# A change to a kernel

A Trainium2 kernel in Tile. Each change is traced through the code before it is run; then its result is given, and at the end why.

## The kernel

This version passes the check below.

~~~python
from contextlib import ExitStack
import concourse.bass as bass
import concourse.tile as tile
from concourse import mybir
from concourse.masks import make_identity
from concourse._compat import with_exitstack
F32 = mybir.dt.float32
AF = mybir.ActivationFunctionType
ALU = mybir.AluOpType
AX = mybir.AxisListType
P = 128
B = 32
NB = P // B
EPS = 1e-5
NEG_BIG = 1e10
SLOPE = 0.2
TINY = 1e-37
G = 2
STEP = 22.4
FILL = 11.0
LEAD = 5 * (STEP - FILL)
IO = 13
class Order:
    def __init__(self):
        self.todo = []
    def at(self, place, fn, *args):
        self.todo.append((place, len(self.todo), fn, args))
    def issue(self):
        for _, _, fn, args in sorted(self.todo, key=lambda t: t[:2]):
            fn(*args)
@with_exitstack
def gat_then_hypergraph_kernel(
    ctx: ExitStack,
    tc: tile.TileContext,
    x: bass.AP,
    adj: bass.AP,
    w0: bass.AP,
    b0: bass.AP,
    a_self: bass.AP,
    a_neigh: bass.AP,
    w1t: bass.AP,
    b1: bass.AP,
    gamma: bass.AP,
    beta: bass.AP,
    w2t: bass.AP,
    b2: bass.AP,
    out: bass.AP,
):
    nc = tc.nc
    N, C, F = x.shape
    H, _, U = w0.shape
    DH = w1t.shape[1]
    KF = F // P
    KH = DH // P
    HB = H // 2
    FB = HB * U
    QH = H // 4
    E = 2 * HB
    U1 = U + 1
    const = ctx.enter_context(tc.tile_pool(name="const", bufs=1))
    io = ctx.enter_context(tc.tile_pool(name="io", bufs=IO))
    wk = ctx.enter_context(tc.tile_pool(name="wk", bufs=2))
    dr = ctx.enter_context(tc.tile_pool(name="dr", bufs=2, space=bass.MemoryType.DRAM))
    gp = ctx.enter_context(tc.tile_pool(name="gp", bufs=2))
    sm = ctx.enter_context(tc.tile_pool(name="sm", bufs=4))
    ps = ctx.enter_context(tc.tile_pool(name="ps", bufs=4, space=bass.MemoryType.PSUM))
    pa = ctx.enter_context(tc.tile_pool(name="pa", bufs=1, space=bass.MemoryType.PSUM))
    ctx.enter_context(tc.manual_schedule())
    def psum(name):
        return ps.tile([P, 512], F32, tag="ps", name=name)
    def psum4(name):
        return pa.tile([P, 4, 512], F32, tag="pa", name=name)
    ident = const.tile([P, P], F32, name="ident")
    make_identity(nc, ident)
    neghalf = const.tile([P, 1], F32, name="neghalf")
    nc.gpsimd.memset(neghalf, -0.5)
    S = [dict() for _ in range(N)]
    SP = [dict() for _ in range(N // G)]
    def load_x(n):
        S[n]["xt"] = io.tile([P, F], F32, tag="xt", name=f"xt_{n}")
        nc.sync.dma_start(S[n]["xt"], x[n])
    def load_adj(g):
        s = SP[g]
        s["at"] = gp.tile([P, G, P], F32, tag="at", name=f"at_{g}")
        nc.sync.dma_start(s["at"], adj[g * G : (g + 1) * G].rearrange("n c e -> c n e"))
        s["w"] = gp.tile([P, G, P], F32, tag="w", name=f"w_{g}")
        nc.sync.dma_start(s["w"], adj[g * G : (g + 1) * G, 0, :].partition_broadcast(P))
    load_x(0)
    ROWS = (a_self, a_neigh, b0, b1, b2)
    rows = const.tile([1, 4 * F + DH], F32, name="rows")
    gb = const.tile([2 * KH, P], F32, name="gb")
    at_row = 0
    row_of = []
    for v in ROWS:
        flat = v.rearrange("h u -> (h u)") if len(v.shape) == 2 else v
        width = flat.shape[0]
        nc.scalar.dma_start(rows[:, at_row : at_row + width], flat.unsqueeze(0))
        row_of.append(at_row)
        at_row += width
    nc.scalar.dma_start(gb[0:KH], gamma.rearrange("(k p) -> k p", p=P))
    nc.scalar.dma_start(gb[KH : 2 * KH], beta.rearrange("(k p) -> k p", p=P))
    load_adj(0)
    w0_sb = const.tile([P, KF, 2, FB + E], F32, name="w0_sb")
    w1_sb = const.tile([P, KF, DH], F32, name="w1_sb")
    w2_sb = const.tile([P, KH, F], F32, name="w2_sb")
    def load_w0(k):
        for b in range(2):
            nc.sync.dma_start(
                w0_sb[:, k, b, 0:FB].rearrange("p (h u) -> p h u", h=HB),
                w0[b * HB : (b + 1) * HB, k * P : (k + 1) * P, :].rearrange(
                    "h p u -> p h u"
                ),
            )
    def load_w1():
        nc.sync.dma_start(w1_sb, w1t.rearrange("(k p) h -> p k h", p=P))
    def load_w2():
        nc.sync.dma_start(w2_sb, w2t.rearrange("(k p) o -> p k o", p=P))
    ones = const.tile([1, P], F32, name="ones")
    nc.vector.memset(ones, 1.0)
    b0_bc = const.tile([P, F], F32, name="b0_bc")
    b1_bc = const.tile([P, DH], F32, name="b1_bc")
    b2_bc = const.tile([P, F], F32, name="b2_bc")
    bw_bc = const.tile([P, F], F32, name="bw_bc")
    gbT = const.tile([P, 2 * KH], F32, name="gbT")
    gmean = const.tile([P, KH], F32, name="gmean")
    a_bc = [psum(f"a_bc_{t}") for t in range(2)]
    an_bc = wk.tile([P, F], F32, tag="h1", name="an_bc")
    def spread(out, at):
        nc.tensor.matmul(out, ones, rows[:, at : at + F], start=True, stop=True)
    def score_rows():
        for t in range(2):
            spread(a_bc[t], row_of[t])
        nc.scalar.copy(an_bc, a_bc[1])
    def score_weights(k):
        for t in range(2):
            prod = wk.tile([P, 2, FB], F32, tag=("v", "zT")[t], name=f"prod_{t}_{k}")
            (nc.vector, nc.gpsimd)[t].tensor_tensor(
                prod,
                w0_sb[:, k, :, 0:FB],
                (a_bc[0], an_bc)[t].rearrange("p (b c) -> p b c", b=2),
                ALU.mult,
            )
            nc.vector.tensor_reduce(
                w0_sb[:, k, :, FB + t * HB : FB + (t + 1) * HB],
                prod.rearrange("p b (h u) -> p b h u", u=U),
                AX.X,
                ALU.add,
            )
    def bias_rows(i, out):
        for q in range(out.shape[1] // F):
            t = psum(f"bias_{i}_{q}")
            spread(t, row_of[i] + q * F)
            nc.scalar.copy(out[:, q * F : (q + 1) * F], t)
    def turn_gb():
        t = psum("gb_ps")
        nc.tensor.transpose(t[:, 0 : 2 * KH], gb, ident[0 : 2 * KH, 0 : 2 * KH])
        nc.vector.tensor_copy(gbT, t[:, 0 : 2 * KH])
        nc.vector.tensor_scalar(gmean, gbT[:, 0:KH], 1.0 / DH, None, ALU.mult)
    EW = P + QH
    pads = []
    for i in range(2):
        pad = const.tile([P, 2 * EW], F32, name=f"pad_{i}")
        nc.vector.memset(pad, 0.0)
        nc.vector.memset(
            pad[:, 0:P].rearrange("p (q y) -> p q y", y=32)[:, :, QH : 2 * QH], 1.0
        )
        nc.vector.memset(
            pad[:, P : 2 * P].rearrange("p (q y) -> p q y", y=32)[:, :, 0:QH], 1.0
        )
        pads.append(pad)
    dh = const.tile([P, QH], F32, name="dh")
    iq = ident.rearrange("p (q y) -> p q y", y=32)
    for j in range(QH):
        nc.vector.tensor_reduce(
            dh[:, j : j + 1], iq[:, :, j : 2 * QH : QH], AX.XY, ALU.add
        )
    diag = const.tile([P, QH, P], F32, name="diag")
    nc.vector.tensor_copy(diag, dh.unsqueeze(2).to_broadcast([P, QH, P]))
    NF = 4
    feats = []
    for i in range(NF):
        t = const.tile([P, H, U1], F32, name=f"feats_{i}")
        nc.gpsimd.memset(t[:, :, U : U + 1], 1.0)
        feats.append(t)
    sw = {}
    def second_rows(key, ks):
        if 0 in ks:
            sw[key] = psum(f"{key}_ps")
        col = gbT[:, KH : 2 * KH] if key == "bw" else gmean
        for k in ks:
            nc.tensor.matmul(
                sw[key],
                col[:, k : k + 1].to_broadcast([P, P]),
                w2_sb[:, k],
                start=(k == 0),
                stop=(k == KH - 1),
            )
    def second_weights():
        nc.scalar.copy(bw_bc, sw["bw"])
        for k in range(KH):
            nc.vector.scalar_tensor_tensor(
                w2_sb[:, k], w2_sb[:, k], gbT[:, k : k + 1], sw["cm"], ALU.mult, ALU.subtract
            )
    def norm_stats(n, key, pieces):
        st = sm.tile([P, len(pieces), 6], F32, tag="st", name=f"st_{key}{n}")
        for j, piece in enumerate(pieces):
            nc.vector.bn_stats(st[:, j, :], piece)
        S[n]["st" + key] = st
    def norm_rstd(n, key):
        mv = sm.tile([P, 2], F32, tag="mv", name=f"mv_{key}{n}")
        nc.vector.bn_aggr(mv, S[n].pop("st" + key))
        ve = sm.tile([P, 1], F32, tag="ve", name=f"ve_{key}{n}")
        nc.gpsimd.tensor_scalar(ve, mv[:, 1:2], EPS, None, ALU.add)
        rstd = sm.tile([P, 1], F32, tag="rstd" + key, name=f"rstd_{key}{n}")
        nc.gpsimd.tensor_tensor(rstd, ve, neghalf, ALU.pow)
        S[n]["mv" + key], S[n]["rstd" + key] = mv, rstd
    def norm_relu(n, key, out, xt):
        mv, rstd = S[n].pop("mv" + key), S[n].pop("rstd" + key)
        nmr = sm.tile([P, 1], F32, tag="nmr" + key, name=f"nmr_{key}{n}")
        nc.gpsimd.tensor_scalar(nmr, mv[:, 0:1], -1.0, rstd, ALU.mult, ALU.mult)
        nc.scalar.activation(out, xt, AF.Relu, bias=nmr, scale=rstd)
    def send(n, key, rows, k):
        d = dr.tile([P, NB, k * B], F32, tag=key + "d", name=f"{key}d_{n}")
        S[n][key + "d"] = d
        nc.sync.dma_start(d, rows.rearrange("p b k y -> p b (k y)"))
    def fetch(n, key, k):
        d = S[n].pop(key + "d")
        m = wk.tile(
            [P, NB, k * B], F32, tag=key + "m", name=f"{key}m_{n}", bufs=1 + (key == "p")
        )
        S[n][key + "m"] = m
        for b in range(NB):
            nc.sync.dma_start(
                m[b * B : (b + 1) * B], d[:, b, :].rearrange("(a x) r -> x a r", x=B)
            )
    def turn(n, key, k, tag, bufs=2):
        S[n][tag] = wk.tile([P, k, P], F32, tag=tag, name=f"{tag}_{n}", bufs=bufs)
        nc.vector.transpose(
            S[n][tag].rearrange("p k (a x) -> p k a x", x=B),
            S[n].pop(key + "m").rearrange("p a (k y) -> p k a y", y=B),
        )
    def adj_masks(g):
        s = SP[g]
        s["neg"] = gp.tile([P, G, P], F32, tag="neg", name=f"neg_{g}")
        nc.gpsimd.tensor_scalar(s["neg"], s["at"], 1.0, NEG_BIG, ALU.subtract, ALU.mult)
        s["hm"] = gp.tile([P, G, P], F32, tag="hm", name=f"hm_{g}")
        nc.vector.tensor_scalar(s["hm"], s["at"], 0.0, None, ALU.not_equal)
        hw = s.pop("w")
        nc.vector.tensor_tensor(hw, s["hm"], hw, ALU.mult)
        deg = sm.tile([P, G], F32, tag="deg", name=f"deg_{g}")
        nc.vector.tensor_reduce(deg, hw, AX.X, ALU.add)
        pos = sm.tile([P, G], F32, tag="pos", name=f"pos_{g}")
        nc.vector.tensor_scalar(pos, deg, 0.0, None, ALU.is_gt)
        nc.vector.tensor_scalar(deg, deg, TINY, None, ALU.max)
        nc.vector.reciprocal(deg, deg)
        s["dn"] = gp.tile([P, G], F32, tag="dn", name=f"dn_{g}", bufs=8)
        nc.vector.tensor_tensor(s["dn"], deg, pos, ALU.mult)
    def adj_turn(g):
        s = SP[g]
        s["a_ps"] = psum(f"a_{g}")
        hm = s.pop("hm")
        for i in range(G):
            nc.tensor.transpose(s["a_ps"][:, i * P : (i + 1) * P], hm[:, i, :], ident)
    def adj_weigh(g):
        s = SP[g]
        a_v = s.pop("a_ps")[:, : G * P].rearrange("p (g c) -> p g c", g=G)
        s["hmT"] = gp.tile([P, G, P], F32, tag="hmT", name=f"hmT_{g}")
        nc.scalar.copy(s["hmT"], a_v)
        be = sm.tile([P, G], F32, tag="be", name=f"be_{g}")
        nc.vector.tensor_reduce(be, s["hmT"], AX.X, ALU.add)
        nc.vector.tensor_scalar(be, be, 1.0, None, ALU.max)
        nc.vector.reciprocal(be, be)
        s["hmb"] = gp.tile([P, G, P], F32, tag="hmb", name=f"hmb_{g}")
        for i in range(G):
            nc.vector.tensor_scalar(
                s["hmb"][:, i, :], s["hmT"][:, i, :], be[:, i : i + 1], None, ALU.mult
            )
    def adj_square(g):
        s = SP[g]
        s["k_ps"] = psum(f"k_{g}")
        hmT, hmb = s.pop("hmT"), s.pop("hmb")
        for i in range(G):
            nc.tensor.matmul(
                s["k_ps"][:, i * P : (i + 1) * P],
                hmT[:, i, :],
                hmb[:, i, :],
                start=True,
                stop=True,
            )
    def adj_keep(g):
        s = SP[g]
        s["kk"] = gp.tile([P, G, P], F32, tag="kk", name=f"kk_{g}", bufs=6)
        nc.scalar.copy(
            s["kk"].rearrange("p g c -> p (g c)"), s.pop("k_ps")[:, : G * P]
        )
    def relu_x(n):
        s = S[n]
        s["xn"] = wk.tile([P, NB, KF, B], F32, tag="xn", name=f"xn_{n}")
        norm_relu(
            n,
            "a",
            s["xn"].rearrange("p b k y -> p k b y"),
            s["xt"].rearrange("p (k b y) -> p k b y", k=KF, y=B),
        )
    def features(n):
        s = S[n]
        s["f"] = psum4(f"f_{n}")
        hT = s.pop("hT")
        for k in range(KF):
            for b in range(2):
                nc.tensor.matmul(
                    s["f"][:, b, 0 : FB + E],
                    hT[:, k, :],
                    w0_sb[:, k, b, :],
                    start=(k == 0),
                    stop=(k == KF - 1),
                )
    def keep_features(n):
        s = S[n]
        f = s.pop("f")
        pad = pads[n % 2]
        for t in range(2):
            nc.vector.tensor_copy(
                pad[:, t * EW : t * EW + P]
                .rearrange("p (b q y) -> p b q y", b=2, y=32)[:, :, :, 0:QH],
                f[:, 0:2, FB + t * HB : FB + (t + 1) * HB].rearrange(
                    "p b (q j) -> p b q j", j=QH
                ),
            )
        nc.vector.tensor_tensor(
            feats[n % NF].rearrange("p (b h) u -> p b h u", b=2)[:, :, :, 0:U],
            f[:, 0:2, 0:FB].rearrange("p b (h u) -> p b h u", u=U),
            b0_bc.rearrange("p (b h u) -> p b h u", b=2, u=U),
            ALU.add,
        )
    def turn_e(n):
        s = S[n]
        s["eT"] = psum(f"eT_{n}")
        pad = pads[n % 2]
        for t in range(2):
            nc.tensor.transpose(
                s["eT"][:, t * P : (t + 1) * P], pad[:, t * P : (t + 1) * P], ident
            )
    def keep_e(n):
        s = S[n]
        eT = s.pop("eT")
        s["lt"] = wk.tile([P, P], F32, tag="lt", bufs=1, name=f"lt_{n}")
        nc.scalar.copy(s["lt"], eT[:, 0:P])
        s["rt"] = wk.tile([P, QH, P], F32, tag="rt", bufs=1, name=f"rt_{n}")
        nc.vector.tensor_tensor(
            s["rt"], diag, eT[:, P : 2 * P].unsqueeze(1).to_broadcast([P, QH, P]), ALU.mult
        )
    def scores(n):
        s = S[n]
        s["d"] = psum4(f"d_{n}")
        lt, rt = s.pop("lt"), s.pop("rt")
        for q in range(4):
            rows = slice(32 * q, 32 * q + 2 * QH)
            nc.tensor.matmul(
                s["d"][:, q, 0 : QH * P],
                lt[rows, :],
                rt[rows].rearrange("k h j -> k (h j)"),
                start=True,
                stop=True,
            )
    def leaky(n):
        s = S[n]
        d = s.pop("d")[:, :, 0 : QH * P]
        s["sc"] = wk.tile([P, H, P], F32, tag="sc", name=f"sc_{n}")
        part = s["sc"].rearrange("p (q h) j -> p q (h j)", q=4)
        nc.scalar.mul(part, d, SLOPE)
        s["dp"] = d, part
    def leaky_max(n):
        d, part = S[n].pop("dp")
        nc.vector.tensor_tensor(part, d, part, ALU.max)
    def mask(n):
        s = S[n]
        neg = SP[n // G]["neg"][:, n % G : n % G + 1, :]
        nc.gpsimd.tensor_tensor(s["sc"], s["sc"], neg.to_broadcast([P, H, P]), ALU.add)
    def row_max(n):
        s = S[n]
        s["nmx"] = sm.tile([P, H], F32, tag="nmx", name=f"nmx_{n}")
        nc.vector.tensor_reduce(s["nmx"], s["sc"], AX.X, ALU.max, negate=True)
    def exps(n):
        s = S[n]
        nmx, sc = s.pop("nmx"), s.pop("sc")
        s["pp"] = wk.tile([P, NB, H, B], F32, tag="pp", name=f"pp_{n}")
        for h in range(H):
            nc.scalar.activation(
                s["pp"][:, :, h, :],
                sc[:, h, :].rearrange("p (b y) -> p b y", y=B),
                AF.Exp,
                bias=nmx[:, h : h + 1],
            )
    def attend(n):
        s = S[n]
        s["av"] = psum4(f"av_{n}")
        pT = s.pop("pT")
        for h in range(H):
            b, j = divmod(h, HB)
            nc.tensor.matmul(
                s["av"][:, b, j * U1 : (j + 1) * U1],
                pT[:, h, :],
                feats[n % NF][:, h, :],
                start=True,
                stop=True,
            )
    def add_attention(n):
        s = S[n]
        av = s.pop("av")[:, 0:2, 0 : HB * U1].rearrange("p b (h u) -> p b h u", u=U1)
        rsum = sm.tile([P, 2, HB], F32, tag="rsum", name=f"rsum_{n}")
        nc.vector.reciprocal(rsum, av[:, :, :, U])
        o = wk.tile([P, 2, HB, U], F32, tag="o", name=f"o_{n}", bufs=1)
        for b in range(2):
            nc.vector.scalar_tensor_tensor(
                o[:, b],
                av[:, b, :, 0:U],
                0.0,
                rsum[:, b, :].unsqueeze(2).to_broadcast([P, HB, U]),
                ALU.max,
                ALU.mult,
            )
        nc.gpsimd.tensor_tensor(
            s["xt"], s["xt"], o.rearrange("p b h u -> p (b h u)"), ALU.add
        )
    def relu_h(n):
        s = S[n]
        s["h1"] = wk.tile([P, F], F32, tag="h1", name=f"h1_{n}")
        norm_relu(n, "b", s["h1"], s["xt"])
    def first_conv(n):
        s = S[n]
        s["z"] = psum(f"z_{n}")
        for k in range(KF):
            nc.tensor.matmul(
                s["z"][:, k * P : (k + 1) * P],
                s["h1"][:, k * P : (k + 1) * P],
                SP[n // G]["kk"][:, n % G, :],
                start=True,
                stop=True,
            )
    def keep_z(n):
        s = S[n]
        s["zT"] = wk.tile([P, KF, P], F32, tag="zT", name=f"zT_{n}")
        nc.scalar.copy(s["zT"].rearrange("p k c -> p (k c)"), s.pop("z"))
    def residual(n):
        s = S[n]
        nc.gpsimd.tensor_tensor(s["xt"], s["xt"], s["h1"], ALU.add)
        nc.gpsimd.tensor_tensor(s["xt"], s["xt"], b2_bc, ALU.add)
    def hidden(n, q, part):
        s = S[n]
        if part == 0:
            s[f"u{q}"] = psum(f"u_{n}_{q}")
        for k in range(part * KF // 2, (part + 1) * KF // 2):
            nc.tensor.matmul(
                s[f"u{q}"],
                s["zT"][:, k, :],
                w1_sb[:, k, q * 512 : (q + 1) * 512],
                start=(k == 0),
                stop=(k == KF - 1),
            )
    def keep_hidden(n, q):
        s = S[n]
        cols = slice(q * 512, (q + 1) * 512)
        if q == 0:
            s["r"] = wk.tile([P, NB, KH, B], F32, tag="r", name=f"r_{n}")
        a = wk.tile([P, 512], F32, tag="a", name=f"a_{n}_{q}")
        nc.vector.scalar_tensor_tensor(
            a,
            s.pop(f"u{q}"),
            SP[n // G]["dn"][:, n % G : n % G + 1],
            b1_bc[:, cols],
            ALU.mult,
            ALU.add,
        )
        nc.scalar.activation(
            s["r"][:, :, q * 4 : (q + 1) * 4, :].rearrange("p b k y -> p k b y"),
            a.rearrange("p (k b y) -> p k b y", k=4, y=B),
            AF.Relu,
        )
    def outward(n, ks):
        s = S[n]
        if 0 in ks:
            s["vp"] = psum(f"v_{n}")
        for k in ks:
            nc.tensor.matmul(
                s["vp"],
                s["rT"][:, k, :],
                w2_sb[:, k, :],
                start=(k == 0),
                stop=(k == KH - 1),
            )
    def keep_v(n):
        s = S[n]
        s["v"] = wk.tile([P, F], F32, tag="v", name=f"v_{n}")
        s.pop("mvc")
        nc.vector.scalar_tensor_tensor(
            s["v"], s.pop("vp"), s.pop("rstdc"), bw_bc, ALU.mult, ALU.add
        )
    def second_conv(n):
        s = S[n]
        s["y"] = psum(f"y_{n}")
        nc.tensor.matmul(
            s["y"], SP[n // G]["kk"][:, n % G, :], s.pop("v"), start=True, stop=True
        )
    def finish(n):
        s = S[n]
        nc.vector.scalar_tensor_tensor(
            s["xt"],
            s.pop("y"),
            SP[n // G]["dn"][:, n % G : n % G + 1],
            s["xt"],
            ALU.mult,
            ALU.add,
        )
        nc.sync.dma_start(out[n], s.pop("xt"))
    order = Order()
    order.at(-30, score_rows)
    for k in range(KF):
        order.at(-40 + k, load_w0, k)
        order.at(-12 + k, score_weights, k)
    order.at(-12, bias_rows, 2, b0_bc)
    order.at(-11.5, turn_gb)
    order.at(-6, load_w1)
    order.at(9.5, bias_rows, 3, b1_bc)
    order.at(9.6, bias_rows, 4, b2_bc)
    order.at(9.7, load_w2)
    order.at(30.1, second_rows, "bw", range(4))
    order.at(34.1, second_rows, "bw", range(4, KH))
    order.at(38.1, second_rows, "cm", range(4))
    order.at(42.1, second_rows, "cm", range(4, KH))
    order.at(46, second_weights)
    for n in range(N):
        t = max(n * FILL, n * STEP - LEAD)
        if n % G == 0:
            g = n // G
            if g:
                order.at(t - 41, load_adj, g)
            order.at(t - 19.2, adj_masks, g)
            order.at(t - 10.8, adj_turn, g)
            order.at(t - 10.4, adj_weigh, g)
            order.at(t + 11.6, adj_square, g)
            order.at(t + 12.1, adj_keep, g)
        if n > 0:
            order.at(t - 34, load_x, n)
        order.at(t - 22, lambda n: norm_stats(n, "a", [S[n]["xt"]]), n)
        order.at(t - 21.5, norm_rstd, n, "a")
        order.at(t - 15.3, relu_x, n)
        order.at(t - 14.3, lambda n: send(n, "x", S[n].pop("xn"), KF), n)
        order.at(t - 11.3, lambda n: fetch(n, "x", KF), n)
        order.at(t - 4.6, lambda n: turn(n, "x", KF, "hT"), n)
        order.at(t, features, n)
        order.at(t + 3.6, keep_features, n)
        order.at(t + 6.2, turn_e, n)
        order.at(t + 6.5, keep_e, n)
        order.at(t + 8.2, scores, n)
        order.at(t + 8.9, leaky, n)
        order.at(t + 10.0, leaky_max, n)
        order.at(t + 11.3, mask, n)
        order.at(t + 13.7, row_max, n)
        order.at(t + 15.0, exps, n)
        order.at(t + 17.7, lambda n: send(n, "p", S[n].pop("pp"), H), n)
        order.at(t + 20.6, lambda n: fetch(n, "p", H), n)
        t += STEP
        order.at(t + 8.4, lambda n: turn(n, "p", H, "pT"), n)
        order.at(t + 15, attend, n)
        order.at(t + 16.7, add_attention, n)
        order.at(t + 19.4, lambda n: norm_stats(n, "b", [S[n]["xt"]]), n)
        order.at(t + 20.2, norm_rstd, n, "b")
        order.at(t + 21.3, relu_h, n)
        t += STEP
        order.at(t - 0.2, residual, n)
        order.at(t + 3.6, first_conv, n)
        order.at(t + 4.5, keep_z, n)
        order.at(t + 6.4, hidden, n, 0, 0)
        order.at(t + 8.8, hidden, n, 0, 1)
        order.at(t + 10.5, keep_hidden, n, 0)
        order.at(t + 12.0, hidden, n, 1, 0)
        order.at(t + 13.5, hidden, n, 1, 1)
        order.at(t + 15.2, keep_hidden, n, 1)
        order.at(t + 18.4, lambda n: send(n, "r", S[n]["r"], KH), n)
        order.at(
            t + 17.1,
            lambda n: norm_stats(
                n,
                "c",
                [
                    S[n]["r"][:, q * 2 : (q + 1) * 2].rearrange("p b k y -> p (b k y)")
                    for q in range(2)
                ],
            ),
            n,
        )
        order.at(t + 18, norm_rstd, n, "c")
        order.at(t + 21.5, lambda n: fetch(n, "r", KH), n)
        t += STEP
        order.at(t + 14.6, lambda n: turn(n, "r", KH, "rT", 3), n)
        order.at(t + 17, outward, n, range(6))
        t += STEP
        order.at(t + 4.4, outward, n, range(6, KH))
        order.at(t + 7.2, keep_v, n)
        order.at(t + 11.0, second_conv, n)
        order.at(t + 12.0, finish, n)
    order.issue()
def kernel(**inputs):
    import numpy as np
    import concourse.bacc as bacc
    from concourse.bass_utils import run_bass_kernel_spmd
    nc = bacc.Bacc("TRN2", target_bir_lowering=False, num_devices=1)
    given = [
        ("x", inputs["x"]),
        ("adj", inputs["adj"]),
        ("w0", inputs["L0_gnn_W"]),
        ("b0", inputs["L0_gnn_b"]),
        ("a_self", inputs["L0_gnn_a_self"]),
        ("a_neigh", inputs["L0_gnn_a_neigh"]),
        ("w1t", np.asarray(inputs["L1_gnn_W1"]).T),
        ("b1", inputs["L1_gnn_b1"]),
        ("gamma", inputs["L1_gnn_gamma"]),
        ("beta", inputs["L1_gnn_beta"]),
        ("w2t", np.asarray(inputs["L1_gnn_W2"]).T),
        ("b2", inputs["L1_gnn_b2"]),
    ]
    arrays, args = {}, []
    for name, a in given:
        a = np.ascontiguousarray(a)
        arrays[f"in_{name}"] = a
        args.append(
            nc.dram_tensor(
                f"in_{name}", a.shape, mybir.dt.from_np(a.dtype), kind="ExternalInput"
            ).ap()
        )
    out = nc.dram_tensor("out_0", arrays["in_x"].shape, F32, kind="ExternalOutput").ap()
    with tile.TileContext(nc) as tc:
        gat_then_hypergraph_kernel(tc, *args, out)
    r = run_bass_kernel_spmd(nc, [arrays], core_ids=[0])
    return r.results[0]["out_0"]
~~~

## The check

Each version is built for the chip and then run in the instruction-level simulator with its race detector on. The run must end, and the outputs must be finite and agree with the reference within bounds. A version can fail by a data race, a semaphore race, a deadlock, NaN or inf, wrong values, a read of memory that it has not written, or a refusal by the build. The simulator fills memory that was never written with NaN and refuses most reads of bytes that still belong to an earlier tile. Tile gives a tile its slot at its first write; tiles of one tag take their slots in the order in which the code first writes them, while other ready work may be reordered; a deadlock over slots is found when the kernel is built.

## Change 1, to the kernel above

~~~diff
--- before.py
+++ after.py
@@ -17,9 +17,7 @@
 TINY = 1e-37
 G = 2
 STEP = 22.4
-FILL = 11.0
-LEAD = 5 * (STEP - FILL)
-IO = 13
+DIRECT = 4
 class Order:
     def __init__(self):
         self.todo = []
@@ -58,7 +56,7 @@
     E = 2 * HB
     U1 = U + 1
     const = ctx.enter_context(tc.tile_pool(name="const", bufs=1))
-    io = ctx.enter_context(tc.tile_pool(name="io", bufs=IO))
+    io = ctx.enter_context(tc.tile_pool(name="io", bufs=8))
     wk = ctx.enter_context(tc.tile_pool(name="wk", bufs=2))
     dr = ctx.enter_context(tc.tile_pool(name="dr", bufs=2, space=bass.MemoryType.DRAM))
     gp = ctx.enter_context(tc.tile_pool(name="gp", bufs=2))
@@ -176,18 +174,17 @@
         )
     diag = const.tile([P, QH, P], F32, name="diag")
     nc.vector.tensor_copy(diag, dh.unsqueeze(2).to_broadcast([P, QH, P]))
-    NF = 4
+    NF = 3
     feats = []
     for i in range(NF):
         t = const.tile([P, H, U1], F32, name=f"feats_{i}")
         nc.gpsimd.memset(t[:, :, U : U + 1], 1.0)
         feats.append(t)
     sw = {}
-    def second_rows(key, ks):
-        if 0 in ks:
-            sw[key] = psum(f"{key}_ps")
+    def second_rows(key):
+        sw[key] = psum(f"{key}_ps")
         col = gbT[:, KH : 2 * KH] if key == "bw" else gmean
-        for k in ks:
+        for k in range(KH):
             nc.tensor.matmul(
                 sw[key],
                 col[:, k : k + 1].to_broadcast([P, P]),
@@ -195,8 +192,9 @@
                 start=(k == 0),
                 stop=(k == KH - 1),
             )
+        if key == "bw":
+            nc.scalar.copy(bw_bc, sw["bw"])
     def second_weights():
-        nc.scalar.copy(bw_bc, sw["bw"])
         for k in range(KH):
             nc.vector.scalar_tensor_tensor(
                 w2_sb[:, k], w2_sb[:, k], gbT[:, k : k + 1], sw["cm"], ALU.mult, ALU.subtract
@@ -219,14 +217,23 @@
         nmr = sm.tile([P, 1], F32, tag="nmr" + key, name=f"nmr_{key}{n}")
         nc.gpsimd.tensor_scalar(nmr, mv[:, 0:1], -1.0, rstd, ALU.mult, ALU.mult)
         nc.scalar.activation(out, xt, AF.Relu, bias=nmr, scale=rstd)
+    def blocks(n, rows):
+        if n < DIRECT:
+            return rows.rearrange("p (k b y) -> p k b y", b=NB, y=B)
+        return rows.rearrange("p (b k y) -> p k b y", b=NB, y=B)
     def send(n, key, rows, k):
+        S[n][key + "r"] = rows
+        if n < DIRECT:
+            return
         d = dr.tile([P, NB, k * B], F32, tag=key + "d", name=f"{key}d_{n}")
         S[n][key + "d"] = d
-        nc.sync.dma_start(d, rows.rearrange("p b k y -> p b (k y)"))
+        nc.sync.dma_start(d, rows.rearrange("p (b c) -> p b c", b=NB))
     def fetch(n, key, k):
+        if n < DIRECT:
+            return
         d = S[n].pop(key + "d")
         m = wk.tile(
-            [P, NB, k * B], F32, tag=key + "m", name=f"{key}m_{n}", bufs=1 + (key == "p")
+            [P, NB, k * B], F32, tag=key + "m", name=f"{key}m_{n}", bufs=2
         )
         S[n][key + "m"] = m
         for b in range(NB):
@@ -234,7 +241,20 @@
                 m[b * B : (b + 1) * B], d[:, b, :].rearrange("(a x) r -> x a r", x=B)
             )
     def turn(n, key, k, tag, bufs=2):
+        rows = S[n].pop(key + "r")
         S[n][tag] = wk.tile([P, k, P], F32, tag=tag, name=f"{tag}_{n}", bufs=bufs)
+        if n < DIRECT:
+            for q in range(k // 4):
+                t = psum(f"{key}t_{n}_{q}")
+                for j in range(4):
+                    at = (q * 4 + j) * P
+                    nc.tensor.transpose(t[:, j * P : (j + 1) * P], rows[:, at : at + P], ident)
+                half = S[n][tag][:, q * 4 : (q + 1) * 4, :].rearrange("p k c -> p (k c)")
+                if q:
+                    nc.scalar.copy(half, t)
+                else:
+                    nc.vector.tensor_copy(half, t)
+            return
         nc.vector.transpose(
             S[n][tag].rearrange("p k (a x) -> p k a x", x=B),
             S[n].pop(key + "m").rearrange("p a (k y) -> p k a y", y=B),
@@ -295,11 +315,11 @@
         )
     def relu_x(n):
         s = S[n]
-        s["xn"] = wk.tile([P, NB, KF, B], F32, tag="xn", name=f"xn_{n}")
+        s["xn"] = wk.tile([P, F], F32, tag="xn", name=f"xn_{n}")
         norm_relu(
             n,
             "a",
-            s["xn"].rearrange("p b k y -> p k b y"),
+            blocks(n, s["xn"]),
             s["xt"].rearrange("p (k b y) -> p k b y", k=KF, y=B),
         )
     def features(n):
@@ -384,10 +404,10 @@
     def exps(n):
         s = S[n]
         nmx, sc = s.pop("nmx"), s.pop("sc")
-        s["pp"] = wk.tile([P, NB, H, B], F32, tag="pp", name=f"pp_{n}")
+        s["pp"] = wk.tile([P, H * P], F32, tag="pp", name=f"pp_{n}")
         for h in range(H):
             nc.scalar.activation(
-                s["pp"][:, :, h, :],
+                blocks(n, s["pp"])[:, h],
                 sc[:, h, :].rearrange("p (b y) -> p b y", y=B),
                 AF.Exp,
                 bias=nmx[:, h : h + 1],
@@ -462,7 +482,7 @@
         s = S[n]
         cols = slice(q * 512, (q + 1) * 512)
         if q == 0:
-            s["r"] = wk.tile([P, NB, KH, B], F32, tag="r", name=f"r_{n}")
+            s["r"] = wk.tile([P, DH], F32, tag="r", name=f"r_{n}")
         a = wk.tile([P, 512], F32, tag="a", name=f"a_{n}_{q}")
         nc.vector.scalar_tensor_tensor(
             a,
@@ -473,7 +493,7 @@
             ALU.add,
         )
         nc.scalar.activation(
-            s["r"][:, :, q * 4 : (q + 1) * 4, :].rearrange("p b k y -> p k b y"),
+            blocks(n, s["r"])[:, q * 4 : (q + 1) * 4],
             a.rearrange("p (k b y) -> p k b y", k=4, y=B),
             AF.Relu,
         )
@@ -520,17 +540,15 @@
         order.at(-12 + k, score_weights, k)
     order.at(-12, bias_rows, 2, b0_bc)
     order.at(-11.5, turn_gb)
-    order.at(-6, load_w1)
+    order.at(2, load_w1)
     order.at(9.5, bias_rows, 3, b1_bc)
     order.at(9.6, bias_rows, 4, b2_bc)
-    order.at(9.7, load_w2)
-    order.at(30.1, second_rows, "bw", range(4))
-    order.at(34.1, second_rows, "bw", range(4, KH))
-    order.at(38.1, second_rows, "cm", range(4))
-    order.at(42.1, second_rows, "cm", range(4, KH))
-    order.at(46, second_weights)
+    order.at(24, load_w2)
+    order.at(50.1, second_rows, "bw")
+    order.at(58.1, second_rows, "cm")
+    order.at(59, second_weights)
     for n in range(N):
-        t = max(n * FILL, n * STEP - LEAD)
+        t = n * STEP
         if n % G == 0:
             g = n // G
             if g:
@@ -583,10 +601,7 @@
             lambda n: norm_stats(
                 n,
                 "c",
-                [
-                    S[n]["r"][:, q * 2 : (q + 1) * 2].rearrange("p b k y -> p (b k y)")
-                    for q in range(2)
-                ],
+                [S[n]["r"][:, q * 512 : (q + 1) * 512] for q in range(2)],
             ),
             n,
         )
~~~

### Trace

1. The hunks in order.
- Constants: `FILL`, `LEAD` and `IO` go; `DIRECT = 4` arrives.
- `io` pool: `bufs` falls from 13 to 8 (tag `xt`).
- `NF` 4→3: `feats` has three persistent buffers, index `n % NF`.
- `second_rows` is undivided and does the `bw_bc` copy itself; `second_weights` loses that copy.
- `blocks`, `send`, `fetch`, `turn`: samples 0 to 3 skip DRAM and use TensorE transposes through tag `ps`. All `m` tags get `bufs=2`.
- `xn`, `pp`, `r` become flat `[P, ...]` tiles, written through `blocks`.
- Schedule: `load_w1` at 2, `load_w2` at 24, `bw` at 50.1, `cm` at 58.1, weights at 59; `t = n * STEP`.
- `norm_stats` "c" takes two flat 512-column slices.

2. Shapes. From the name and the code F=512, KF=4; `keep_hidden` runs q=0,1 in 512 columns, so DH=1024 and KH=8. H is not printed. H=8, U=64 gives QH=2 and 264 columns per bank in `features`; the trace uses it.

3. Removed names. `IO` appeared only in the pool line, `LEAD` only in the old `t`, and `FILL` in the old `t` and in the line that set `LEAD`. No printed use is left. `DIRECT`, `NB`, `B` are module names, visible in `blocks`.

4. Layout. Does each branch of `blocks` agree with its reader? For n<4, `"p (k b y) -> p k b y"` puts element (k,b,y) at k*128+b*32+y, the natural order. `turn` takes `rows[:, at : at + P]` with at=(q*4+j)*128, so chunk k is transposed into `S[n][tag][:, k, :]`. For n>=4, `"p (b k y) -> p k b y"` places it at b*k*32+k*32+y, the earlier tile's layout, and `send` splits `(b c)` by 4 into `[P, 4, k*32]`, matching `d`. The old route gives out[b*32+y, k, a*32+x] = rows[a*32+x, k*128+b*32+y], a plain transpose per k. Both branches yield the same operand.

5. `norm_stats` "c" for n>=4: columns 0..511 are b=0,1 and 512..1023 are b=2,3, each with all eight k, as before. For n<4 they are k=0..3 and k=4..7. Both cover all 1024 values in equal counts, so mean and variance over the row agree.

6. Dictionary keys. `send` writes `xr`, `pr`, `rr`; `turn` pops them. Is any name already taken? `"r"`, `"d"`, `"rt"`, `"lt"`, `"dp"` differ from these. `xd`, `pd`, `rd`, `xm`, `pm`, `rm` are made only for n>=4, and the direct branch returns before `pop(key + "m")`. The rows are sent before every turn: x at t-14.3 before t-4.6, p at t+17.7 before t+30.8, r at t+63.2 before t+81.8.

7. Legality of the transposes. Input is F32 in SBUF, `[128,128]`, with `ident` `[128,128]`; the output is F32 at columns 0,128,256,384 of one 512-column tile, exactly one 2 KiB bank. The Trainium skill's PSUM page says `first_mm` clears written bits but not data; four transposes packed in one bank do not accumulate, so the earlier three chunks survive. VectorE and ScalarE then read PSUM as fp32 and write SBUF, which both may do. With k=8, q=0 goes to VectorE and q=1 to ScalarE in separate tiles, hence separate banks.

8. PSUM tag `ps`, 4 slots. Can the added tiles exhaust it? Phases modulo 22.4: z 3.6–4.5, eT 6.2–6.5, u0 6.4–10.5, y 11.0–12.0, adjacency 11.6–12.1, u1 12.0–15.2, vp 17–29.6. Direct tiles: p two at 8.4, r two at 14.6, x one at 17.8.
- At 6.4: vp, eT, u0 make three.
- At 8.4: vp ended at 7.2; u0 plus two make three.
- Around 12.0: y, adjacency, u1 make three, in whichever order the tie falls.
- At 14.6: u1 plus two make three.
- x(3) is at 62.6, before vp(0) at 84.2, so they never meet.
At the start `a_bc[0]` lives to -9 with `bias`, `gb_ps`, `a_0` between, unchanged for n=0; x(0)'s tile comes at -4.6, later. No allocation needs a reader issued after it.

9. `cm` and `bw`. `bw` is written and copied within 50.1. `cm` is made at 58.1 and last read at 59; beside it only u1(0), 56.8–60.0, lives, as `k_1` ended at 56.9 and p(1) was at 53.2. Both read raw `w2_sb` after `load_w2` at 24, before the in-place scaling at 59. The first `outward` is at 67.2+17=84.2 and the first `keep_v` at 96.8. The order of raw, scaled, used holds. `load_w1` at 2 precedes `hidden(0)` at 51.2.

10. The four-bank tag `pa`, one slot: f at 0–3.6, d at 8.2–10.0, av of the previous sample at 15–16.7, next f at 22.4. No overlap in issue order, from the first sample on.

11. `xt` with 8 slots: load at t-34, finish at t+101.6. Sample n+8 loads at t+145.2, after the store of n is issued, so its slot wait has an already issued releaser. `feats`: n is read at t+37.4; n+3 overwrites at t+70.8, and these persistent tiles carry tracked dependencies.

12. Longer life of direct rows. `xn`: write t-15.3, read t-4.6; next use of its slot at t+29.5. `pp`: t+15 to t+30.8; n+2 at t+59.8. `r`: t+55.3 to t+81.8; n+2 at t+100.1. `pT` is written at t+30.8 and read to t+37.4, bufs 2. `rT` is written at t+81.8 and read to t+94, bufs 3. At the n=3 to n=4 boundary, `xm`, `pm`, `rm` start fresh.

13. Other rotating tags at the uniform pace. `neg` is last read at t+33.7, while g+2 writes at t+70.4. `kk` is last read at t+123, its reuse is 268.8 after its own write. `rstdc` lives t+62.8 to t+96.8, and sample n+4 reaches it at t+152.4. `h1` starts with `an_bc`, last read near -9, before h1(0) at 43.7.

14. Space. `io` gives back 5×2 KiB and `feats` 8*65*4=2080 B; `xm` adds 2 KiB and `rm` 4 KiB. The net falls, so no limit is approached.

15. Weighing. No fault was found in layout, order, slots or space. The riskiest new access is the pair of direct PSUM tiles at 14.6 beside u1; it closes on `keep_v` having released vp by 7.2 and on at most three of four slots live. The remaining risk is in the builder's handling of slots under `manual_schedule`, not printed. The forecast is that the version passes.

Verdict before the run: it passes the check (chance of passing: 90 in 100).

### Result

The version passed the check.

## Why change 1 passed

A near version deadlocked:

~~~text
DeadlockException: Deadlock detected!
Tile r_3_1122 (needed by I-1125, InstActivation from kernel.py::498) is waiting for a slot of tag 'r' of pool 'wk' (bufs=2); all of that tag's slots are held by r_1_894, r_2_991.
Tile rt_1_0_1170 (needed by I-1171, InstMatmult from kernel.py::254) is waiting for a slot of tag 'ps' of pool 'ps' (bufs=4); all of that tag's slots are held by k_3_1134, u_3_1_1139, v_0_1074, z_4_1155.
If the tiles on a line above must be live at the same time, raise bufs= for their tag or give some of them another tag.
  line 651, in kernel: with tile.TileContext(nc) as tc:
~~~

From that version to this one:

~~~diff
--- before.py
+++ after.py
@@ -18,7 +18,4 @@
 G = 2
 STEP = 22.4
-FILL = 11.0
-LEAD = 5 * (STEP - FILL)
-IO = 13
 DIRECT = 4
 class Order:
@@ -60,5 +57,5 @@
     U1 = U + 1
     const = ctx.enter_context(tc.tile_pool(name="const", bufs=1))
-    io = ctx.enter_context(tc.tile_pool(name="io", bufs=IO))
+    io = ctx.enter_context(tc.tile_pool(name="io", bufs=8))
     wk = ctx.enter_context(tc.tile_pool(name="wk", bufs=2))
     dr = ctx.enter_context(tc.tile_pool(name="dr", bufs=2, space=bass.MemoryType.DRAM))
@@ -178,5 +175,5 @@
     diag = const.tile([P, QH, P], F32, name="diag")
     nc.vector.tensor_copy(diag, dh.unsqueeze(2).to_broadcast([P, QH, P]))
-    NF = 4
+    NF = 3
     feats = []
     for i in range(NF):
@@ -237,5 +234,5 @@
         d = S[n].pop(key + "d")
         m = wk.tile(
-            [P, NB, k * B], F32, tag=key + "m", name=f"{key}m_{n}", bufs=1 + (key == "p")
+            [P, NB, k * B], F32, tag=key + "m", name=f"{key}m_{n}", bufs=2
         )
         S[n][key + "m"] = m
@@ -552,5 +549,5 @@
     order.at(59, second_weights)
     for n in range(N):
-        t = max(n * FILL, n * STEP - LEAD)
+        t = n * STEP
         if n % G == 0:
             g = n // G
~~~

The tightest place is tag `r`, two slots, combined with the four `ps` slots. The direct `turn` reads the rows itself, so sample n's slot of `r` is held until t+81.8, where the old route let go after `send` at t+63.2 and the statistics at t+61.9.

`t = n * STEP` keeps it right: sample n+2 first writes `r` at t+100.1.

The near version used `max(n * FILL, n * STEP - LEAD)`, starting samples 1, 2, 3 at 11, 22, 33. There `r_3` is first written at 88.3, while `turn` of `r_1` comes at 92.8. The message shows the `r_3` activation waiting on `r_1`, `r_2`, and `rt_1_0` waiting on `k_3`, `u_3_1`, `v_0`, `z_4`.

The readers that would free those follow: `adj_keep` (89.5) and `keep_z` (93.3) sit on ScalarE after the blocked activation; `keep_hidden` (93.0) reads `u_3_1` on VectorE, after the copy out of `rt_1_0` (92.8); `outward` finishes `v_0` at 94, after the transposes at 92.8. Likely that order on each engine closes the cycle.

A late reader alone was not fatal: `r_2` (77.3) also precedes `turn` of `r_0` (81.8), yet `r_2` holds a slot. The rule, from code and message: when all of a tag's slots are held, the release of at least one of them must not depend on work behind the waiter. The passing kernel before the change had the same `FILL` pace, protected by the DRAM route, which needed no `ps` tile and freed `r` early.

On a chip. No chip run of this version is shown, and a pass in the simulator leaves that open.

The trace in hindsight. The forecast was right. Step 12 decided it, with `r` read at t+81.8 and its slot reused at t+100.1; step 8 supplied the PSUM half, two direct tiles beside `u1` at 14.6, three of four slots. Those two tags are the ones in the near version's message. Step 15 named the PSUM pair and not `r` as the riskiest. Steps 2 and 14 rest on H=8, which is not printed. The result settles the open doubt of step 15 about slots under `manual_schedule`.

To carry over. When a software-pipelined kernel gets a direct path that keeps a tile until a later stage, recompute for every start interval, warm-up included, whether the next write that needs its slot is issued after the last read. Where it is not, check that the read can still get its own PSUM slot without work behind the blocked write.
